# A change to a kernel

A Trainium2 kernel in raw Bass. Each change is traced through the code before it is run; then its result is given, and at the end why.

## The inputs

From the reference program:

~~~python
kernel_name = 'mk_sandwich_d1_jaxref_r8_d1d55c'
~~~

The reference program's inputs, by name, type and shape:

~~~text
L0_attn_x: float32 [4, 1024, 128]
L0_attn_W_dq: float32 [128, 32]
L0_attn_W_uq: float32 [32, 128]
L0_attn_W_dkv: float32 [128, 32]
L0_attn_W_uk: float32 [32, 128]
L0_attn_W_uv: float32 [32, 128]
L0_attn_W_o: float32 [128, 128]
L0_ffn_wqkv: float32 [2, 128, 1536]
L0_ffn_q_scale: float32 [2, 64]
L0_ffn_k_scale: float32 [2, 64]
L0_ffn_wo: float32 [2, 512, 128]
L0_ffn_ln_g: float32 [2, 128]
L0_ffn_ln_b: float32 [2, 128]
L0_ffn_w1: float32 [2, 128, 682]
L0_ffn_b1: float32 [2, 682]
L0_ffn_w2: float32 [2, 341, 128]
L0_ffn_b2: float32 [2, 128]
~~~

## The kernel

This version passes the check below. Parts that the changes do not touch are left out, as marked.

~~~python
import math
from contextlib import ExitStack
import numpy as np
import concourse.bass as bass
from concourse import mybir
F32 = mybir.dt.float32
BF16 = mybir.dt.bfloat16
ALU = mybir.AluOpType
ACT = mybir.ActivationFunctionType
AX = mybir.AxisListType
B, S, D = 4, 1024, 128
P = 128
NT = B * S // P
TB = S // P
NCH = NT // 4
# ... lines 16 to 29 left out
DEPTH, HEADS, DH, WIN = 2, 8, 64, 64
# ... lines 31 to 33 left out
HID = int(D * 4 * 2 / 3)
HC = 114
HCS = [HC, HC, HID - 2 * HC]
def ge(eng, sem, count):
    if isinstance(count, int) and count <= 0:
        return
    eng.wait_ge(sem, count)
def carry_wait(dve, sb):
    dve.memset(sb["spare"], 0.0)
def load_half(sp, io, sb, b, g, half):
    into = sb["stack_in"][half][g]
    q_src = io["q_parts"][b, half, g].rearrange("a d j n -> (a d) (j n)").unsqueeze(1).broadcast_to((3 * DK, 3, HG * 512))
    k_src = io["k_parts"][b, half, g].rearrange("d r j n -> (d r) (j n)").unsqueeze(0).broadcast_to((3, 3 * DK, HG * 512))
    sp.dma_start(sb["qs"][0:ROWS, g, half, :, :], q_src).then_inc(into, 16)
    sp.dma_start(sb["ks"][0:ROWS, g, half, :, :], k_src).then_inc(into, 16)
def load_group(sp, io, sb, b, g):
    for half in range(2):
        load_half(sp, io, sb, b, g, half)
def send_parts(sp, io, sb, c):
    pair, half, place, parts_out = c // 2, c % 2, c % PARTS, sb["parts_out"]
# ... lines 54 to 65 left out
    def tile(name, shape, dt=F32):
        nonlocal at
        t = nc.alloc_sbuf_tensor_at(name, shape, dt, offset=at)
        at += -(-math.prod(shape[1:]) * (2 if dt is BF16 else 4) // 32) * 32
        return t
    return tile
def project(nc, io, sb):
    with ExitStack() as ctx:
        tile = shelf(nc, sb["arena"] + PROB_AT)
        def sem(name):
            return ctx.enter_context(nc.semaphore(name))
# ... lines 77 to 88 left out
        psT = ctx.enter_context(nc.psum_tensor("p_psT", [P, 2, 512], F32))
# ... lines 90 to 92 left out
        x_in = [sem("x_first"), sem("x_second"), sem("x_third"), sem("x_fourth"), sem("x_rest")]
        w_in, shift_done = sem("w_in"), sem("shift_done")
        stats_done, mean_done, var_done, rstd_done = sem("stats_done"), sem("mean_done"), sem("var_done"), sem("rstd_done")
        xn_done, xnT_done, xnT_copied = sem("xn_done"), sem("xnT_done"), sem("xnT_copied")
        down_turned, down_copied, w_done = sem("down_turned"), sem("down_copied"), sem("w_done")
        qk_done, v_done, v_copied = sem("qk_done"), sem("v_done"), sem("v_copied")
        hi_done, rem1_done, mid_done, parts_done = sem("hi_done"), sem("rem1_done"), sem("mid_done"), sem("parts_done")
        parts_out = sb["parts_out"]
        ones_set, w_copied = sem("ones_set"), sem("w_copied")
# ... lines 102 to 161 left out
        def _(pool):
            pool.memset(sb["mhalf"], -0.5).then_inc(ones_set, 1)
            pool.memset(sb["eps"], EPS).then_inc(ones_set, 1)
            pool.memset(sb["v_flat"], 1.0).then_inc(ones_set, 1)
            def powers(c, par):
                pool.wait_ge(mean_done, c + 1)
                at_least(pool, xn_done, 0, c, -1)
                pool.tensor_tensor(ve[:, par, :], mv[:, par, :, 1], sb["eps"][:, 0:4], ALU.add).then_inc(var_done, 1)
                pool.wait_ge(var_done, c + 1)
                pool.tensor_tensor(rstd[:, par, :], ve[:, par, :], sb["mhalf"][:, 0:4], ALU.pow).then_inc(rstd_done, 1)
# ... lines 172 to 178 left out
        def _(dve):
            def mean(c, par):
                if c < 5:
                    dve.wait_ge(x_in[c], 16)
                for t in range(4):
                    i = dve.bn_stats(stats[:, par, t, :], sb["x"][:, c * 4 + t, :])
                i.then_inc(stats_done, 1)
                dve.wait_ge(stats_done, c + 1)
                at_least(dve, shift_done, 0, c, -1)
                at_least(dve, rstd_done, 0, c, -1)
                carry_wait(dve, sb)
                for t in range(4):
                    i = dve.bn_aggr(mv[:, par, t, :], stats[:, par, t, :])
                i.then_inc(mean_done, 1)
            def shifts(c, par):
                dve.wait_ge(rstd_done, c + 1)
                at_least(dve, xn_done, 0, c, -1)
                dve.scalar_tensor_tensor(out=shift[:, par, :], in0=mv[:, par, :, 0], scalar=-1.0, in1=rstd[:, par, :],
                                         op0=ALU.mult, op1=ALU.mult).then_inc(shift_done, 1)
            def remainder(c, par):
                for w in range(2):
                    dve.wait_ge(hi_done, 2 * c + w + 1)
                    dve.tensor_tensor(rem[:, par, w, :], psQK[:, w, :], parts[c % PARTS][:, w, 0, :], ALU.subtract).then_inc(rem1_done, 1)
            def low(c, par, w):
                place = c % PARTS
                dve.wait_ge(mid_done, 2 * c + w + 1)
                dve.tensor_tensor(parts[place][:, w, 2, :], rem[:, par, w, :], parts[place][:, w, 1, :], ALU.subtract).then_inc(parts_done, 1)
# ... lines 206 to 337 left out
def at_least(eng, sem, base, t, k):
    if isinstance(t, int) and t + k <= 0:
        return
    eng.wait_ge(sem, base + t + k)
W_PIECES = 4
W_LOADS = 16 * (1 + 2 * DEPTH + W_PIECES)
LATE_LOADS = 16 * (1 + DEPTH)
# ... lines 345 to 347 left out
def load_scales(sp, io, sb):
    for l in range(DEPTH):
        for w, name in ((0, "q_scale"), (1, "k_scale")):
            sp.dma_start(sb["scales"][:, l, w, :], io[name][l:l + 1, :].broadcast_to((P, DH))).then_inc(sb["w_in"], 16)
def load_qkv_piece(sp, io, sb, piece):
    n = DEPTH * 3 * INNER // W_PIECES
    l, first = piece * n // (3 * INNER), piece * n % (3 * INNER)
    sp.dma_start(sb["wqkv"][:, piece * n:(piece + 1) * n], io["wqkv"][l][:, first:first + n]).then_inc(sb["w_in"], 16)
def load_late_weights(sp, io, sb):
    loads = [(sb["mask_w"], io["c_mask_w"])]
    for l in range(DEPTH):
# ... lines 359 to 361 left out
def load_mlp_weights(nc, sp, io, sb, layer):
    w_in, w2, b1 = sb["f_in"], sb["w2"], sb["b1"]
    sp.dma_start(sb["w1"], io["w1"][layer]).then_inc(w_in, 16)
    w2_l = io["w2"][layer]
    sp.dma_start(w2[:, 0:2, :], w2_l[0:2 * HC, :].rearrange("(c p) n -> p c n", p=HC)).then_inc(w_in, 16)
    sp.dma_start(w2[0:HCS[2], 2, :], w2_l[2 * HC:HID, :]).then_inc(w_in, 16)
# ... lines 368 to 377 left out
def attend_and_layers(nc, io, sb):
    with ExitStack() as ctx:
        def early(name, shape, dt=F32):
            return ctx.enter_context(nc.sbuf_tensor(name, shape, dt))
        def sem(name):
            return ctx.enter_context(nc.semaphore(name))
# ... lines 384 to 397 left out
        wqkv = tile("w_wqkv", [P, DEPTH * 3 * INNER])
        v = [tile(f"w_v{r}_", [P, INNER]) for r in range(2)]
        scales = tile("w_scales", [P, DEPTH, 2, DH])
# ... lines 401 to 403 left out
        tile = shelf(nc, arena + QS_AT)
        cos, sin = tile("w_cos", [P, TB, 2, DH]), tile("w_sin", [P, TB, 2, DH])
        raw = tile("w_raw", [P, 2, 2 * INNER])
        wo, mask_w = tile("w_wo", [P, DEPTH * 4 * D]), tile("w_mask", [P, TB, P], BF16)
        v += [tile("w_v2_", [P, INNER])]
        w_prob = tile("w_prob", [P, 2, 2, 4, P])
        tile = shelf(nc, arena + KS_AT)
        t1, rot = tile("w_t1", [P, 2, 2 * INNER]), tile("w_rot", [P, 2, 2 * INNER])
        vb = [tile(f"w_vb{r}_", [P, INNER]) for r in range(4)]
        qT, w_oT = tile("w_qT", [P, 2, 4, P]), tile("w_oT", [P, 4, P])
        v += [tile("w_v3_", [P, INNER])]
        tile = shelf(nc, arena + V_AT)
        sq, t2 = tile("w_sq", [P, 2 * INNER]), tile("w_t2", [P, 2 * INNER])
        hT = [tile("w_hT0", [P, P + 1])] + hT
        tile = shelf(nc, arena + V_AT + 9216)
        w1, w2 = tile("f_w1", [P, 2 * HID]), tile("f_w2", [HC, 3, D])
        b1, b2 = tile("f_b1", [HC, 2, 3]), tile("f_b2", [P, D])
        lg, lb = tile("f_lg", [P, 1]), tile("f_lb", [P, 1])
        shift, carry_m = tile("f_shift", [P, P]), tile("f_carry", [P, P])
        f_stats, f_mv = tile("f_stats", [P, 2, 4, 2, 6]), tile("f_mv", [P, 2, 4, 2])
# ... lines 424 to 429 stand in the diff
        last = tile("f_last", [P, NCH + 1, WIN])
        ss, ssm, rn = early("w_ss", [P, 2, 16, 2]), early("w_ssm", [P, 2, 24]), early("w_rn", [P, 2, 24])
        bias = early("w_bias", [P, 2, HEADS])
        den, rden = early("w_den", [P, 2, HEADS]), early("w_rden", [P, 2, HEADS])
        spent = sb["o_tok"].rearrange("p t n -> p (t n)")
        act_t = spent[0:HC, 0:6 * 512].rearrange("p (r m n) -> p r m n", r=2, m=3)
        hn = spent[:, 6 * 512:8 * 512].rearrange("p (r t n) -> p r t n", r=2, t=4)
        yn = raw[:, :, :].rearrange("p r (t n) -> p r t n", n=D)[:, :, 0:4, :]
        sb["wqkv"], sb["scales"], sb["wo"], sb["mask_w"] = wqkv[:, :], scales[:, :, :, :], wo[:, :], mask_w[:, :, :]
        sb["w1"], sb["w2"], sb["b1"], sb["b2"] = w1[:, :], w2[:, :, :], b1[:, :, :], b2[:, :]
        sb["lg"], sb["lb"], sb["shift"], sb["carry_m"] = lg[:, :], lb[:, :], shift[:, :], carry_m[:, :]
        with ExitStack() as banks:
            psM = banks.enter_context(nc.psum_tensor("a_psM", [P, MRING, 512], F32))
            psE = banks.enter_context(nc.psum_tensor("a_psE", [P, NRING, 512], F32))
        psEb = psE[:, :, :].bitcast(BF16)
        psQK = ctx.enter_context(nc.psum_tensor("w_psQK", [P, 2, 512], F32))
        psT0 = ctx.enter_context(nc.psum_tensor("w_psT0_", [P, 512], F32))
        psV = ctx.enter_context(nc.psum_tensor("w_psV", [P, 512], F32))
        psS = ctx.enter_context(nc.psum_tensor("w_psS", [P, 2, 512], F32))
        psT1 = ctx.enter_context(nc.psum_tensor("w_psT1_", [P, 512], F32))
        psO = ctx.enter_context(nc.psum_tensor("psO", [P, 512], F32))
# ... lines 451 to 453 left out
        psY = [psT[1], psO[:, :]]
        stack_in, nm_in = sb["stack_in"], [sem("nm_in_a"), sem("nm_in_b")]
        m_ready, m_read = sem("m_ready"), sem("m_read")
        e_ready, e_read = sem("e_ready"), sem("e_read")
        masked, av_done, o_copied, rec_done = sem("masked"), sem("av_done"), sem("o_copied"), sem("rec_done")
        nm_merged, nm_step, nm_parts = sem("nm_merged"), sem("nm_step"), sem("nm_parts")
        m_o_done, m_o_copied = sem("m_o_done"), sem("m_o_copied")
        m_stats_done, m_mean_done = [sem("m_stats_a"), sem("m_stats_x")], [sem("m_mean_a"), sem("m_mean_x")]
        m_var_done, m_rstd_done = [sem("m_var_a"), sem("m_var_x")], [sem("m_rstd_a"), sem("m_rstd_x")]
        m_shift_done = [sem("m_shift_a"), sem("m_shift_x")]
        an_done, x1_done, xf_done = sem("m_an_done"), sem("m_x1_done"), sem("m_xf_done")
        w_in, late_in, tab_in, tables, zeroed = sb["w_in"], sb["late_in"], sem("w_tab_in"), sem("w_tables"), sem("w_zeroed")
        vb_in = [sem(f"w_vb_in{r}") for r in range(4)]
        xT_done, hT_copied, carried = sem("w_xT_done"), sem("w_hT_copied"), sem("w_carried")
        qk_done, v_done, sq_done, ss_done, ssm_done, rn_done = (sem("w_" + x) for x in ("qk_done", "v_done", "sq_done", "ss_done", "ssm_done", "rn_done"))
        v_copied, raw_done, t1_done, t2_done, rot_done, unit_done = (sem("w_" + x) for x in ("v_copied", "raw_done", "t1_done", "t2_done", "rot_done", "unit_done"))
        qkT_done, qT_copied, kT_copied = sem("w_qkT_done"), sem("w_qT_copied"), sem("w_kT_copied")
        s_done, bias_done, exp_done = sem("w_s_done"), sem("w_bias_done"), sem("w_exp_done")
        rden_done, prob_done = sem("w_rden_done"), sem("w_prob_done")
        pT_done, pT_copied = [sem("w_pT_done0"), sem("w_pT_done1")], [sem("w_pT_copied0"), sem("w_pT_copied1")]
        lav_done, oT_copied, y_done, xw_done = sem("w_av_done"), sem("w_oT_copied"), sem("w_y_done"), sem("w_xf_done")
        f_in, last_set = sb["f_in"], sem("f_last_set")
        shifted, f_stats_done, f_mean_done, f_var_done, f_rstd_done = (sem("f_" + x) for x in ("shifted", "stats_done", "mean_done", "var_done", "rstd_done"))
        hn_done, hnT_done, f_hT_done, u_done, gate_done, act_done = (sem("f_" + x) for x in ("hn_done", "hnT_done", "hT_done", "u_done", "gate_done", "act_done"))
# ... lines 478 to 483 stand in the diff
        GROUPS = range(NSTAGE * NGR)
        MIX_NORMS = (3, 7)
        def send_maxima(queue, s, half):
            queue.wait_ge(e_read, E_SLOT["n", s, half] + 1)
            cols = slice(512 * half, 512 * half + 512)
            queue.dma_start(qs[ROWS:KROWS, s % NG, half, :, :], nmT[:, s % 2, cols].unsqueeze(1).broadcast_to((NM, HG, 512))).then_inc(nm_in[half], 16)
        @block.sync
        def _(sp):
            def spread_v(T):
                r = T % 4
                sp.wait_ge(v_copied, T + 1)
                ge(sp, lav_done, 2 * T - 4)
                sp.dma_start(vb[r][WIN:P, :], v[r][0:WIN, :]).then_inc(vb_in[r], 16)
                sp.dma_start(vb[(r + 1) % 4][0:WIN, :], v[r][WIN:P, :]).then_inc(vb_in[r], 16)
            def load_tables():
                sp.dma_start(cos[:, :, :, :], io["c_cos"]).then_inc(tab_in, 16)
                sp.dma_start(sin[:, :, :, :], io["c_sin"]).then_inc(tab_in, 16)
            for c in (2, 3):
                send_parts(sp, io, sb, c)
            for half in range(2):
# ... lines 504 to 521 left out
                    load_output_weights(sp, io, sb)
                if 1 <= e < 3:
                    for c in (2 * e + 2, 2 * e + 3):
                        send_parts(sp, io, sb, c)
                if e == 3:
                    for place in range(PARTS):
                        sp.wait_ge(sb["parts_out"][place], 16 * 6 * (1 + (place < NCH - PARTS)))
                    load_scales(sp, io, sb)
                if 4 <= e < 4 + W_PIECES:
                    load_qkv_piece(sp, io, sb, e - 4)
            sp.wait_ge(av_done, (NSTAGE - 1) * NGR)
            load_late_weights(sp, io, sb)
            for half in range(2):
                sp.wait_ge(nm_in[half], 16 * NSTAGE)
            sp.wait_ge(zeroed, 4)
            for T in range(DEPTH * NT):
                if T > 0 and T % NT == 0:
                    sp.wait_ge(t1_done, T)
                    sp.wait_ge(t2_done, T)
                    load_tables()
                if T % NT == 8:
# ... lines 543 to 552 stand in the diff
                s, (i, j, kc) = u // NMU, MAX_UNITS[u % NMU]
                g, r = s % NG, max_slot(u)
                if u % NMU in (0, NM_A):
                    pe.wait_ge(stack_in[u % NMU // NM_A][g], 32 * (s // NG + 1))
                n = min(512, (i + 1) * P - 512 * kc)
                share = max_share(u)
                at = u % share * n
                if u % share == 0:
                    ge(pe, m_read, r - MRING + 1)
                if LEAD <= u < LEAD + 3 * FAST and u % 2 == 0:
                    pe.matmul(psM[:, m_bank(r), at:at + P], sb["ident"], sb["x"][:, 0, :], start=True, stop=True)
                mm = pe.matmul(psM[:, m_bank(r), at:at + n], qs[0:ROWS, g, i // 4, j, i % 4 * P:(i % 4 + 1) * P], ks[0:ROWS, g, kc, j, 0:n],
                               start=True, stop=True)
                if u % share == share - 1:
                    mm.then_inc(m_ready, 1)
            def score(G, j):
                e, (qc, kt) = G // NGR, EXP_GROUPS[G % NGR]
                g, r = e % NG, E_SLOT["s", G, j]
                q0 = max(512 * qc, kt * P)
                w = 512 * (qc + 1) - q0
                if kt == 0 and j == 0:
# ... lines 574 to 644 left out
            def turn_x(T):
                layer, t = T // NT, T % NT
                ge(pe, xm_done, NCH * (layer - 1) + t // 4 + 1)
# ... lines 648 to 658 left out
                pe.transpose(out, sb["xf"][:, T % NT, :], sb["ident"]).then_inc(xT_done, 1)
# ... lines 660 to 675 left out
            def turn_qk(T):
# ... lines 677 to 680 left out
                if layer > 0 and t == 0:
                    pe.wait_ge(xm_done, NCH * layer - 1)
# ... lines 683 to 718 left out
            def block_values(T, b):
                r = T % 4
                pe.wait_ge(pT_copied[b], T + 1)
                if b == 0:
                    if T == 0:
                        pe.wait_ge(m_o_copied, 3)
                    if T % NT == 0:
                        ge(pe, xm_done, T // NT * NCH)
# ... lines 727 to 779 left out
            def shift_half(C):
# ... lines 781 to 788 left out
                pe.matmul(h, shift[:, :], sb["xf"][:, 4 * c:4 * c + 4, WIN:D], start=True, stop=False, skip_group_check=True)
                pe.matmul(h[:, 0, :], carry_m[:, :], last[:, c, :], start=False, stop=False, skip_group_check=True)
                pe.matmul(h[:, 1:4, :], carry_m[:, :], sb["xf"][:, 4 * c:4 * c + 3, WIN:D], start=False, stop=True, skip_group_check=True).then_inc(shifted, 1)
# ... lines 792 to 799 left out
            def up(C):
                layer, c = C // NCH, C % NCH
                pe.wait_ge(f_hT_done, C + 1)
                n = 0
                for m in range(3):
                    for w in (1, 0):
                        if c == 0 and n < 2:
                            pe.wait_ge(exp_done, 2 * (layer + 1) * NT - 1 + n)
                        if c == 0 and n == 2:
                            pe.wait_ge(pT_copied[0], (layer + 1) * NT)
                        ge(pe, gate_done if (n - 3) % 2 == 0 else act_done, 3 * C + (n - 3) // 2 + 1)
                        M = HCS[m]
                        pe.matmul(psU[n % 3][0:M, :], w1[:, w * HID + m * HC:w * HID + m * HC + M], f_hT[:, C % 2, :],
                                  start=True, stop=True).then_inc(u_done, 1)
                        n += 1
            def down(C):
                layer, c = C // NCH, C % NCH
                p = C % 2
                pe.wait_ge(act_done, 3 * C + 3)
                ge(pe, xm_done, C - 1)
                if c == 0:
                    pe.wait_ge(pT_copied[1], (layer + 1) * NT)
                if c == 1:
                    pe.wait_ge(xw_done, (layer + 1) * NT)
                for t in range(4):
                    for m in range(3):
# ... lines 826 to 831 stand in the diff
                    pe.wait_ge(m_read, M_TAIL)
                    turn_x(0)
                if G == LAST_G - 11:
                    pe.wait_ge(w_in, W_LOADS)
                    turn_x(1)
                    project_qk(0, (0,))
                if G == LAST_G - 10:
                    project_qk(0, (1,))
                if G == LAST_G - 9:
                    project_v(0)
                if G == LAST_G - 6:
                    pe.wait_ge(m_read, M_TAIL + 1)
                    turn_x(2)
                    project_qk(1, (0,))
                if G == LAST_G - 5:
                    project_qk(1, (1,))
                if G == LAST_G - 4:
                    project_v(1)
                if G == LAST_G - 2:
                    pe.wait_ge(m_read, M_TAIL + 2)
# ... lines 852 to 889 left out
            for layer in range(DEPTH):
# ... lines 891 to 918 left out
                if layer + 1 < DEPTH:
# ... lines 920 to 933 left out
        def _(act):
# ... lines 935 to 986 left out
            def layers_input(b, h):
                act.wait_ge(m_shift_done[1], b + 1)
                for t in range(4):
                    n = TB * b + 4 * h + t
                    i = act.activation(sb["xf"][:, n, :], sb["x"][:, n, :], ACT.Identity, scale=rstd_of(1, b, h, t), bias=m_shift[:, 1, h, t:t + 1])
# ... lines 992 to 1080 left out
            def gelu(C, m):
                M = HCS[m]
                act.wait_ge(u_done, 6 * C + 2 * m + 1)
                ge(act, act_done, 3 * C + m - 2)
                act.activation(gate[0:M, m, :], psU[2 * m % 3][0:M, :], ACT.Gelu, bias=b1[0:M, 1, m:m + 1]).then_inc(gate_done, 1)
            def normal_y(c):
# ... lines 1087 to 1089 left out
                for t in range(4):
                    i = act.activation(yn[:, p, t, :], sb["xf"][:, 4 * c + t, :], ACT.Identity, scale=l_rstd[:, p, t:t + 1], bias=l_shift[:, p, t:t + 1])
# ... lines 1092 to 1110 left out
            copy_outputs(NSTAGE - 1, 1)
            squares(2)
            for layer in range(DEPTH):
                C0, T0 = layer * NCH, (layer + 1) * NT
                final = layer + 1 == DEPTH
                for s in range(1 if layer == 0 else 0, NT + 1):
                    window_slot(layer, s)
                act.wait_ge(f_in, (layer + 1) * MLP_LOADS)
                affine(C0)
                copy_pT(T0 - 1)
                affine(C0 + 1)
                for m in range(3):
                    gelu(C0, m)
                copy_oT(T0 - 1)
                for c in range(2, NCH):
                    affine(C0 + c)
                    for m in range(3):
                        gelu(C0 + c - 1, m)
                    if final and c >= 4:
                        normal_y(c - 4)
# ... lines 1131 to 1137 stand in the diff
                    copy_hT(T0 + 1)
                    copy_raw(T0)
                    gelu(C0 + NCH - 1, 0)
                    squares(T0)
                    gelu(C0 + NCH - 1, 1)
                    gelu(C0 + NCH - 1, 2)
        @block.gpsimd
        def _(pool):
            def mask(G):
                p = prob[G % NPROB][:, :, 0:P]
                pool.wait_ge(e_read, E_SLOT["s", G, HG - 1] + 1)
                pool.affine_select(p, p, [[0, HG], [1, P]], ALU.is_ge, 0.0, base=0, channel_multiplier=-1).then_inc(masked, 1)
            def cut_maxima(s, half):
                step = (2 * s + half) * 3
                tiles = slice(4 * half, 4 * half + 4)
                whole = nm[:, s % 2, 0, tiles, :].rearrange("p i j -> p (i j)")
                part = [nmp[:, s % 2, tiles, :, a].rearrange("p i j -> p (i j)") for a in range(3)]
                if half == 0:
                    pool.wait_ge(m_read, max_slot(s * NMU + NM_A - 1) + 1)
                else:
# ... lines 1158 to 1162 left out
                pool.tensor_tensor(nmr[:, half, :], whole, part[0], ALU.subtract).then_inc(nm_step, 1)
# ... lines 1164 to 1166 left out
                pool.tensor_tensor(part[2], nmr[:, half, :], part[1], ALU.subtract).then_inc(nm_parts, 1)
            def add_a(b, h):
                pool.wait_ge(an_done, 2 * b + h + 1)
                x = sb["x"][:, TB * b + 4 * h:TB * b + 4 * h + 4, :]
                pool.tensor_tensor(x, x, attn[:, h, :, :], ALU.add).then_inc(x1_done, 1)
            def powers_m(w, b):
# ... lines 1173 to 1175 left out
                pool.tensor_tensor(ve, var, sb["eps"][:, 0:8], ALU.add).then_inc(m_var_done[w], 1)
                pool.wait_ge(m_var_done[w], b + 1)
                pool.tensor_tensor(m_rstd[:, w, :, :].rearrange("p h t -> p (h t)"), ve, sb["mhalf"][:, 0:8], ALU.pow).then_inc(m_rstd_done[w], 1)
            def rotate(T):
# ... lines 1180 to 1182 left out
                for half in range(2):
                    for w in range(2):
                        tab = sin[:, T % TB, w, half * 32:half * 32 + 32].unsqueeze(1).broadcast_to((P, HEADS, 32))
                        i = pool.tensor_tensor(out[:, w, :, half, :], src[:, w, :, 1 - half, :], tab, ALU.mult)
# ... lines 1187 to 1190 left out
                pool.tensor_tensor(rot[:, T % 2, :], t1[:, T % 2, :], t2[:, :], ALU.add).then_inc(rot_done, 1)
            def norms(T):
# ... lines 1193 to 1199 left out
                pool.tensor_tensor(rn[:, T % 2, 0:n], ssm[:, T % 2, 0:n], sb["mhalf"][:, 0:n], ALU.pow).then_inc(rn_done, 1)
            def tables_of(layer):
                pool.wait_ge(tab_in, 32 * (layer + 1))
                for w in range(2):
                    sc = sb["scales"][:, layer:layer + 1, w, :].broadcast_to((P, TB, DH))
                    pool.tensor_tensor(cos[:, :, w, :], cos[:, :, w, :], sc, ALU.mult).then_inc(tables, 1)
                    for half in range(2):
                        sc = sb["scales"][:, layer:layer + 1, w, 32 - 32 * half:64 - 32 * half].broadcast_to((P, TB, 32))
                        part = slice(32 * half, 32 * half + 32)
                        pool.tensor_tensor(sin[:, :, w, part], sin[:, :, w, part], sc, ALU.mult).then_inc(tables, 1)
            def powers(C):
                p = C % 2
                pool.wait_ge(f_mean_done, C + 1)
                ge(pool, hn_done, C - 1)
                pool.tensor_tensor(f_ve[:, p, :], f_mv[:, p, :, 1], sb["eps"][:, 0:4], ALU.add).then_inc(f_var_done, 1)
                pool.wait_ge(f_var_done, C + 1)
                pool.tensor_tensor(f_rstd[:, p, :], f_ve[:, p, :], sb["mhalf"][:, 0:4], ALU.pow).then_inc(f_rstd_done, 1)
            def add_b2(C):
                c = C % NCH
                pool.wait_ge(hn_done, C + 1)
                xs = sb["xf"][:, 4 * c:4 * c + 4, :]
                pool.tensor_tensor(xs, xs, b2[:, :].unsqueeze(1).broadcast_to((P, 4, D)), ALU.add).then_inc(b2_added, 1)
            def powers_y(c):
                p = c % 2
                pool.wait_ge(l_mean_done, c + 1)
                ge(pool, yn_done, c - 1)
# ... lines 1226 to 1231 stand in the diff
                pool.tensor_tensor(xs, yn[:, c % 2, :, :], xs, ALU.add).then_inc(out_done, 1)
            cut_maxima(0, 0)
            cut_maxima(0, 1)
            for G in GROUPS:
                e, n = G // NGR, G % NGR
                qc, kt = EXP_GROUPS[n]
                if kt >= 4 * qc:
                    mask(G)
                if n == 2 and e + 1 < NSTAGE:
                    cut_maxima(e + 1, 0)
                if n == 9 and e + 1 < NSTAGE:
                    cut_maxima(e + 1, 1)
                for b in range(B - 1):
                    for h in range(2):
                        if project_group(b, 1) + 5 + 2 * h == G:
                            add_a(b, h)
                    for w in range(2):
                        if project_group(b, 1) + 2 + 12 * w == G:
                            powers_m(w, b)
                if G == LAST_G - 8:
# ... lines 1252 to 1254 left out
                if G == LAST_G:
                    norms(1)
            for layer in range(DEPTH):
                C0 = layer * NCH
                final = layer + 1 == DEPTH
                if layer > 0:
                    pool.wait_ge(tables, layer * 6 + 6)
                for T in range(layer * NT if layer > 0 else 2, layer * NT + NT):
                    norms(T)
                    rotate(T)
                pool.wait_ge(f_in, (layer + 1) * MLP_LOADS)
                for c in range(NCH):
                    powers(C0 + c)
                    if c > 0:
                        add_b2(C0 + c - 1)
                    if not final and c == 4:
                        tables_of(layer + 1)
                    if final and c >= 4:
                        powers_y(c - 4)
                    if final and c >= 5:
# ... lines 1275 to 1284 stand in the diff
            def maximum(u):
                s, (i, j, kc) = u // NMU, MAX_UNITS[u % NMU]
                r = max_slot(u)
                n = min(512, (i + 1) * P - 512 * kc)
                if s > 1 and u % NMU in (0, NM_A):
                    dve.wait_ge(nm_parts, 2 * (s - 2) + (u % NMU == NM_A) + 1)
                share = max_share(u)
                at = u % share * n
                if u % share == 0:
                    dve.wait_ge(m_ready, r + 1)
                scores, low = psM[:, m_bank(r), at:at + n], nm[:, s % 2, kc, i, j:j + 1]
                if kc == i // 4:
                    d = dve.tensor_tensor_reduce(scores, scores, sb["mask_q"][:, 512 - n:512], -1.0, -3.0 * NEG, ALU.add, ALU.min, low)
                else:
                    d = dve.tensor_reduce(low, scores, AX.X, ALU.max, negate=True)
                if u % share == share - 1:
                    d.then_inc(m_read, 1)
            def merge(s):
                dve.wait_ge(m_read, max_slot(s * NMU + NMU - 1) + 1)
                low = nm[:, s % 2, 0, 4:TB, :]
                dve.tensor_tensor(low, low, nm[:, s % 2, 1, 4:TB, :], ALU.min).then_inc(nm_merged, 1)
            def outputs(e, qc):
# ... lines 1307 to 1313 left out
                dve.tensor_tensor(out, ps[:, :, :, 0:DK], rec[:, qc, :, :].unsqueeze(3).broadcast_to((P, 4, HG, DK)), ALU.mult).then_inc(m_read, 1)
            def shift_m(w, b):
# ... lines 1316 to 1322 left out
                dve.scalar_tensor_tensor(out=m_shift[:, w, :, :], in0=m_mv[:, w, :, :, 0], scalar=-1.0, in1=rstd,
                                         op0=ALU.mult, op1=ALU.mult).then_inc(m_shift_done[w], 1)
            def moments_m(w, b, h, source):
                for t in range(4):
                    i = dve.bn_stats(m_stats[:, w, h, t, :], source(t))
# ... lines 1328 to 1330 left out
                carry_wait(dve, sb)
                for t in range(4):
                    i = dve.bn_aggr(m_mv[:, w, h, t, :], m_stats[:, w, h, t, :])
# ... lines 1334 to 1340 left out
            def add_a(b, h):
                dve.wait_ge(an_done, 2 * b + h + 1)
                x = sb["x"][:, TB * b + 4 * h:TB * b + 4 * h + 4, :]
                dve.tensor_tensor(x, x, attn[:, h, :, :], ALU.add).then_inc(x1_done, 1)
# ... lines 1345 to 1357 left out
            def carry(T):
# ... lines 1359 to 1361 left out
                dve.tensor_scalar(hT[p][WIN:P, 0:1], hT[1 - p][WIN:P, P:P + 1], sb["carry"][WIN:P, T % TB:T % TB + 1], None,
                                  ALU.mult).then_inc(carried, 1)
            def sums(T):
                dve.wait_ge(sq_done, T + 1)
                dve.tensor_reduce(ss[:, T % 2, :, 0], sq[:, :].rearrange("p (h d) -> p h d", d=DH), AX.X, ALU.add).then_inc(ss_done, 1)
                dve.wait_ge(ss_done, T + 1)
                ge(dve, rn_done, T - 1)
                if T in MIX_NORMS:
                    w = MIX_NORMS.index(T)
                    dve.wait_ge(m_mean_done[w], 2 * B)
                    dve.tensor_tensor(ssm[:, T % 2, 16:24].rearrange("p (h t) -> p h t", h=2), m_mv[:, w, :, :, 1],
                                      sb["eps"][:, 0:8].rearrange("p (h t) -> p h t", h=2), ALU.add).then_inc(m_var_done[w], 1)
                dve.tensor_reduce(ssm[:, T % 2, 0:16], ss[:, T % 2, :, :], AX.X, ALU.max).then_inc(ssm_done, 1)
            def cosines(T):
# ... lines 1376 to 1379 left out
                dve.tensor_tensor(t1[:, T % 2, :].rearrange("p (w h d) -> p w h d", w=2, d=DH), psQK[:, :, :].rearrange("p w (h d) -> p w h d", d=DH),
                                  cos[:, T % TB, :, :].unsqueeze(2).broadcast_to((P, 2, HEADS, DH)), ALU.mult).then_inc(t1_done, 1)
            def normalise(T):
# ... lines 1383 to 1385 left out
                dve.tensor_tensor(both, both, rn[:, T % 2, 0:16].unsqueeze(2).broadcast_to((P, 16, DH)), ALU.mult).then_inc(unit_done, 1)
# ... lines 1387 to 1399 left out
            def divide(T):
# ... lines 1401 to 1405 left out
                dve.tensor_tensor(pr, pr, rden[:, p, :].unsqueeze(2).broadcast_to((P, HEADS, P)), ALU.mult).then_inc(prob_done, 1)
            def residual(T):
                dve.wait_ge(y_done, T + 1)
                t = T % NT
                dve.tensor_tensor(sb["xf"][:, t, :], sb["xf"][:, t, :], psO[:, 0:P], ALU.add).then_inc(xw_done, 1)
# ... lines 1411 to 1446 left out
            def set_last(layer):
# ... lines 1448 to 1450 left out
                src = sb["xf"].rearrange("p (b u t) n -> p b u t n", b=B, u=2)[:, :, 0, 3, WIN:D]
                dst = last[:, 0:NCH, :].rearrange("p (b u) n -> p b u n", u=2)[:, :, 1, :]
                dve.tensor_copy(dst, src).then_inc(last_set, 1)
            def statistics(C):
                p, c = C % 2, C % NCH
                dve.wait_ge(shifted, C + 1)
                for t in range(4):
                    dve.bn_stats(f_stats[:, p, t, 0, :], sb["xf"][:, 4 * c + t, 0:WIN])
                    i = dve.bn_stats(f_stats[:, p, t, 1, :], psH[:, p, t * WIN:(t + 1) * WIN])
                i.then_inc(f_stats_done, 1)
                dve.wait_ge(f_stats_done, C + 1)
                carry_wait(dve, sb)
                for t in range(4):
                    i = dve.bn_aggr(f_mv[:, p, t, :], f_stats[:, p, t, :, :].rearrange("p a b -> p (a b)"))
                i.then_inc(f_mean_done, 1)
            def norm(C):
# ... lines 1467 to 1469 left out
                for t in range(4):
                    dve.tensor_scalar(hn[:, p, t, 0:WIN], sb["xf"][:, 4 * c + t, 0:WIN], f_mv[:, p, t, 0:1], f_rstd[:, p, t:t + 1], ALU.subtract, ALU.mult)
                    i = dve.tensor_scalar(hn[:, p, t, WIN:D], psH[:, p, t * WIN:(t + 1) * WIN], f_mv[:, p, t, 0:1], f_rstd[:, p, t:t + 1], ALU.subtract, ALU.mult)
                i.then_inc(hn_done, 1)
            def gated(C, m):
                p = C % 2
                M = HCS[m]
                dve.wait_ge(u_done, 6 * C + 2 * m + 2)
                dve.wait_ge(gate_done, 3 * C + m + 1)
                if m == 0:
                    ge(dve, m_done, C - 1)
                dve.scalar_tensor_tensor(out=act_t[0:M, p, m, :], in0=psU[(2 * m + 1) % 3][0:M, :], scalar=b1[0:M, 0, m:m + 1],
                                         in1=gate[0:M, m, :], op0=ALU.add, op1=ALU.mult).then_inc(act_done, 1)
            def residual_m(C):
                c = C % NCH
                xs = sb["xf"][:, 4 * c:4 * c + 4, :]
                dve.wait_ge(m_done, C + 1)
                dve.wait_ge(b2_added, C + 1)
                dve.tensor_tensor(xs, xs, psY[C % 2].rearrange("p (t n) -> p t n", t=4), ALU.add).then_inc(xm_done, 1)
            def moments_y(c):
                p = c % 2
                dve.wait_ge(xm_done, (DEPTH - 1) * NCH + c + 1)
                for t in range(4):
                    i = dve.bn_stats(l_stats[:, p, t, :], sb["xf"][:, 4 * c + t, :])
                i.then_inc(l_stats_done, 1)
                dve.wait_ge(l_stats_done, c + 1)
                ge(dve, l_shift_done, c - 1)
                carry_wait(dve, sb)
# ... lines 1498 to 1503 stand in the diff
                ge(dve, yn_done, c - 1)
                dve.scalar_tensor_tensor(out=l_shift[:, p, :], in0=l_mv[:, p, :, 0], scalar=-1.0, in1=l_rstd[:, p, :],
                                         op0=ALU.mult, op1=ALU.mult).then_inc(l_shift_done, 1)
            def copy_hT(T):
                dve.wait_ge(xT_done, T + 1)
                ge(dve, v_done, T - 1)
                ge(dve, carried, T)
                dve.tensor_copy(hT[T % 2][0:WIN, 0:P], psT[0][0:WIN, 0:P])
                dve.tensor_copy(hT[T % 2][WIN:P, 1:P + 1], psT[0][WIN:P, 0:P]).then_inc(hT_copied, 1)
            def copy_raw(T):
                dve.wait_ge(qk_done, 2 * T + 2)
                dve.tensor_copy(raw[:, T % 2, :].rearrange("p (w n) -> p w n", w=2), psQK[:, :, :]).then_inc(raw_done, 1)
            def squares(T):
                dve.wait_ge(raw_done, T + 1)
                ge(dve, ss_done, T)
                dve.tensor_tensor(sq[:, :], raw[:, T % 2, :], raw[:, T % 2, :], ALU.mult).then_inc(sq_done, 1)
            def copy_v(T):
                dve.wait_ge(v_done, T + 1)
                dve.tensor_copy(v[T][:, :], psV[:, :]).then_inc(v_copied, 1)
            def rotate(T):
# ... lines 1524 to 1526 left out
                for half in range(2):
                    for w in range(2):
                        tab = sin[:, T % TB, w, half * 32:half * 32 + 32].unsqueeze(1).broadcast_to((P, HEADS, 32))
                        i = dve.tensor_tensor(out[:, w, :, half, :], src[:, w, :, 1 - half, :], tab, ALU.mult)
# ... lines 1531 to 1533 left out
                dve.tensor_tensor(rot[:, T % 2, :], t1[:, T % 2, :], t2[:, :], ALU.add).then_inc(rot_done, 1)
            def scale_tables():
                dve.wait_ge(tab_in, 32)
                for w in range(2):
                    sc = sb["scales"][:, 0:1, w, :].broadcast_to((P, TB, DH))
                    dve.tensor_tensor(cos[:, :, w, :], cos[:, :, w, :], sc, ALU.mult).then_inc(tables, 1)
                    for half in range(2):
                        sc = sb["scales"][:, 0:1, w, 32 - 32 * half:64 - 32 * half].broadcast_to((P, TB, 32))
                        part = slice(32 * half, 32 * half + 32)
                        dve.tensor_tensor(sin[:, :, w, part], sin[:, :, w, part], sc, ALU.mult).then_inc(tables, 1)
# ... lines 1544 to 1593 left out
            for layer in range(DEPTH):
                C0, T0 = layer * NCH, (layer + 1) * NT
                final = layer + 1 == DEPTH
# ... lines 1597 to 1609 left out
                for m in range(3):
                    gated(C0, m)
                norm(C0 + 2)
                residual_m(C0)
                statistics(C0 + 3)
                residual(T0 - 1)
                for m in range(3):
                    gated(C0 + 1, m)
                norm(C0 + 3)
                for c in range(4, NCH + 1):
                    residual_m(C0 + c - 3)
                    if c < NCH:
                        statistics(C0 + c)
                    if final and c >= 5:
                        shift_y(c - 5)
                    for m in range(3):
                        gated(C0 + c - 2, m)
                    if c < NCH:
                        norm(C0 + c)
                    if final:
                        moments_y(c - 4)
# ... lines 1631 to 1645 stand in the diff
                    carry(T0 + 1)
                    cosines(T0)
                    gated(C0 + NCH - 1, 0)
                    sums(T0)
                    gated(C0 + NCH - 1, 1)
                    gated(C0 + NCH - 1, 2)
                    residual_m(C0 + NCH - 1)
def latent_attention_and_window_layers(nc, io):
    io["q_parts"] = nc.dram_tensor("q_parts", (B, 2, NG, 3, DK, HG, 512), BF16).ap()
    io["k_parts"] = nc.dram_tensor("k_parts", (B, 2, NG, DK, 3, HG, 512), BF16).ap()
    with ExitStack() as ctx:
        def tile(name, shape, dt=F32):
            return ctx.enter_context(nc.sbuf_tensor(name, shape, dt))
        sb = {
            "x": tile("x_sb", [P, NT, D])[:, :, :],
            "ident": tile("ident", [P, P])[:, :],
            "ident_b": tile("ident_b", [P, P], BF16)[:, :],
            "mhalf": tile("mhalf", [P, 24])[:, :],
            "eps": tile("eps", [P, 16])[:, :],
            "spare": tile("spare", [P, 1])[:, :],
# ... lines 1666 to 1670 left out
        sb["xf"] = tile("xf_sb", [P, NT, D])[:, :, :]
# ... lines 1672 to 1681 left out
        sb["w_in"], sb["late_in"] = ctx.enter_context(nc.semaphore("w_w_in")), ctx.enter_context(nc.semaphore("w_late_in"))
        sb["f_in"], sb["wo_in"] = ctx.enter_context(nc.semaphore("f_w_in")), ctx.enter_context(nc.semaphore("m_wo_in"))
        sb["parts_out"] = [ctx.enter_context(nc.semaphore(f"parts_out{par}")) for par in range(PARTS)]
        sb["stack_in"] = [[ctx.enter_context(nc.semaphore(f"stack_in{half}_{g}")) for g in range(NG)] for half in range(2)]
# ... lines 1686 to 1704 left out
    half = np.arange(0, DH, 2, dtype=f)
# ... lines 1706 to 1718 left out
_INS = {"x": "L0_attn_x", "W_dq": "L0_attn_W_dq", "W_uq": "L0_attn_W_uq", "W_dkv": "L0_attn_W_dkv",
        "W_uk": "L0_attn_W_uk", "W_uv": "L0_attn_W_uv", "W_o": "L0_attn_W_o", "wqkv": "L0_ffn_wqkv",
        "q_scale": "L0_ffn_q_scale", "k_scale": "L0_ffn_k_scale", "wo": "L0_ffn_wo", "ln_g": "L0_ffn_ln_g",
        "ln_b": "L0_ffn_ln_b", "w1": "L0_ffn_w1", "b1": "L0_ffn_b1", "w2": "L0_ffn_w2", "b2": "L0_ffn_b2"}
# ... lines 1723 to 1735 left out
~~~

## The check

Each version is built for the chip and then run in the instruction-level simulator with its race detector on. The run must end, and the outputs must be finite and agree with the reference within bounds. A version can fail by a data race, a semaphore race, a deadlock, NaN or inf, wrong values, a read of memory that it has not written, or a refusal by the build. The simulator fills memory that was never written with NaN and refuses most reads of bytes that still belong to an earlier tile. The race detector takes semaphore waits and drains, with what follows from them, as order. Queue order serves between TensorE's matmuls and transposes, except in the row-tile case below; on another engine it does not order a compute instruction's write after an earlier compute instruction's read, whatever the distance. It also counts as data races, when nothing orders them, two engines on one PSUM bank and 32-partition quadrant, reads included; two matmuls from different row tiles of one tiling mode into one bank and quadrant; and two Pool instructions in which different Q7 cores both read or both write the same 16 partitions, the cores being counted from each operand's start partition. A wait on an engine's compute instruction covers its earlier compute instructions. Most reads of SBUF or PSUM bytes last written under another tensor's name are refused, padding included.

## Change 1, to the kernel above

~~~diff
--- before.py
+++ after.py
@@ -424,6 +424,7 @@
         f_ve, f_rstd = tile("f_ve", [P, 2, 4]), tile("f_rstd", [P, 2, 4])
         l_stats, l_mv = tile("l_stats", [P, 2, 4, 6]), tile("l_mv", [P, 2, 4, 2])
         l_ve, l_rstd, l_shift = tile("l_ve", [P, 2, 4]), tile("l_rstd", [P, 2, 4]), tile("l_shift", [P, 2, 4])
+        end_stats, end_mv, end_ve, end_rstd = tile("end_stats", [P, 4, 6]), tile("end_mv", [P, 4, 2]), tile("end_ve", [P, 4]), tile("end_rstd", [P, 4])
         tile = shelf(nc, arena + PROB_AT)
         kT = tile("w_kT", [P, 2, 4, WIN + S])
         pT, f_hT = tile("w_pT", [P, 2, 4, P]), tile("f_hT", [P, 2, 512])
@@ -478,6 +479,7 @@
         m_done, b2_added, xm_done = sem("f_y_done"), sem("f_b2_added"), sem("f_xf_done")
         l_stats_done, l_mean_done, l_var_done, l_rstd_done, l_shift_done, yn_done, out_done = (sem("l_" + x) for x in ("stats_done", "mean_done", "var_done", "rstd_done", "shift_done", "yn_done", "y_done"))
         y_out = sem("l_y_out")
+        end_stats_done, end_mean_done, end_var_done, end_rstd_done, centred, half_done = (sem("end_" + x) for x in ("stats_done", "mean_done", "var_done", "rstd_done", "centred", "half_done"))
         MLP_LOADS = 16 * 14
         out_v = io["out"].rearrange("b (t p) c -> p (b t) c", p=P)
         block = ctx.enter_context(nc.Block())
@@ -543,10 +545,14 @@
                     ge(sp, xm_done, T // NT * NCH)
                     load_mlp_weights(nc, sp, io, sb, T // NT)
                 spread_v(T)
-            for c in range(NCH):
+            for c in range(NCH - 1):
                 sp.wait_ge(out_done, c + 1)
                 sp.dma_start(out_v[:, 4 * c:4 * c + 4, :], sb["x"][:, 4 * c:4 * c + 4, :]).then_inc(y_out, 16)
-            sp.wait_ge(y_out, 16 * NCH)
+            for half in range(2):
+                t0 = 4 * (NCH - 1) + 2 * half
+                sp.wait_ge(half_done, half + 1)
+                sp.dma_start(out_v[:, t0:t0 + 2, :], sb["x"][:, t0:t0 + 2, :]).then_inc(y_out, 16)
+            sp.wait_ge(y_out, 16 * (NCH + 1))
         @block.tensor
         def _(pe):
             def max_unit(u):
@@ -826,6 +832,8 @@
                         M = HCS[m]
                         i = pe.matmul(psY[p][:, t * P:(t + 1) * P], act_t[0:M, p, m, t * P:(t + 1) * P], w2[0:M, m, :],
                                       start=(m == 0), stop=(m == 2))
+                    if t == 1 and C == DEPTH * NCH - 1:
+                        i.then_inc(m_done, 1)
                 i.then_inc(m_done, 1)
             def window_head(G):
                 if G == LAST_G - 12:
@@ -1131,7 +1139,7 @@
                 if final:
                     for m in range(3):
                         gelu(C0 + NCH - 1, m)
-                    for c in range(NCH - 4, NCH):
+                    for c in range(NCH - 4, NCH - 1):
                         normal_y(c)
                 else:
                     copy_hT(T0)
@@ -1226,6 +1234,11 @@
                 pool.tensor_tensor(l_ve[:, p, :], l_mv[:, p, :, 1], sb["eps"][:, 0:4], ALU.add).then_inc(l_var_done, 1)
                 pool.wait_ge(l_var_done, c + 1)
                 pool.tensor_tensor(l_rstd[:, p, :], l_ve[:, p, :], sb["mhalf"][:, 0:4], ALU.pow).then_inc(l_rstd_done, 1)
+            def powers_end():
+                pool.wait_ge(end_mean_done, 1)
+                pool.tensor_tensor(end_ve[:, :], end_mv[:, :, 1], sb["eps"][:, 0:4], ALU.add).then_inc(end_var_done, 1)
+                pool.wait_ge(end_var_done, 1)
+                pool.tensor_tensor(end_rstd[:, :], end_ve[:, :], sb["mhalf"][:, 0:4], ALU.pow).then_inc(end_rstd_done, 1)
             def finish(c):
                 pool.wait_ge(yn_done, c + 1)
                 xs = sb["x"][:, 4 * c:4 * c + 4, :]
@@ -1275,10 +1288,11 @@
                         finish(c - 5)
                 add_b2(C0 + NCH - 1)
                 if final:
-                    for c in range(NCH - 4, NCH):
+                    for c in range(NCH - 4, NCH - 1):
                         powers_y(c)
                         finish(c - 1)
-                    finish(NCH - 1)
+                    powers_end()
+                    finish(NCH - 2)
         @block.vector
         def _(dve):
             dve.wait_ge(sb["const_in"], 48)
@@ -1498,6 +1512,38 @@
                 for t in range(4):
                     i = dve.bn_aggr(l_mv[:, p, t, :], l_stats[:, p, t, :])
                 i.then_inc(l_mean_done, 1)
+            def residual_end(half):
+                C, t0 = DEPTH * NCH - 1, 4 * (NCH - 1) + 2 * half
+                xs = sb["xf"][:, t0:t0 + 2, :]
+                dve.wait_ge(m_done, C + 1 + half)
+                dve.wait_ge(b2_added, C + 1)
+                dve.tensor_tensor(xs, xs, psY[C % 2][:, 256 * half:256 * half + 256].rearrange("p (t n) -> p t n", t=2), ALU.add).then_inc(xm_done, 1)
+            def statistics_end(half):
+                dve.wait_ge(xm_done, DEPTH * NCH + half)
+                for t in (2 * half, 2 * half + 1):
+                    i = dve.bn_stats(end_stats[:, t, :], sb["xf"][:, 4 * (NCH - 1) + t, :])
+                i.then_inc(end_stats_done, 1)
+            def aggregate_end():
+                dve.wait_ge(end_stats_done, 2)
+                carry_wait(dve, sb)
+                for t in range(4):
+                    i = dve.bn_aggr(end_mv[:, t, :], end_stats[:, t, :])
+                i.then_inc(end_mean_done, 1)
+            def centre_end():
+                dve.wait_ge(end_mean_done, 1)
+                for t in range(4):
+                    xs = sb["xf"][:, 4 * (NCH - 1) + t, :]
+                    i = dve.tensor_scalar(xs, xs, end_mv[:, t, 0:1], None, ALU.subtract)
+                i.then_inc(centred, 1)
+            def finish_end():
+                dve.wait_ge(centred, 1)
+                dve.wait_ge(end_rstd_done, 1)
+                for t in range(4):
+                    k = 4 * (NCH - 1) + t
+                    i = dve.scalar_tensor_tensor(out=sb["x"][:, k, :], in0=sb["xf"][:, k, :], scalar=end_rstd[:, t:t + 1],
+                                                 in1=sb["x"][:, k, :], op0=ALU.mult, op1=ALU.add)
+                    if t % 2 == 1:
+                        i.then_inc(half_done, 1)
             def shift_y(c):
                 p = c % 2
                 dve.wait_ge(l_rstd_done, c + 1)
@@ -1631,15 +1677,20 @@
                 if final:
                     residual_m(C0 + NCH - 2)
                     shift_y(NCH - 4)
-                    for m in range(3):
-                        gated(C0 + NCH - 1, m)
+                    gated(C0 + NCH - 1, 0)
                     moments_y(NCH - 3)
+                    gated(C0 + NCH - 1, 1)
+                    gated(C0 + NCH - 1, 2)
                     shift_y(NCH - 3)
                     moments_y(NCH - 2)
-                    residual_m(C0 + NCH - 1)
-                    moments_y(NCH - 1)
+                    residual_end(0)
+                    statistics_end(0)
                     shift_y(NCH - 2)
-                    shift_y(NCH - 1)
+                    residual_end(1)
+                    statistics_end(1)
+                    aggregate_end()
+                    centre_end()
+                    finish_end()
                 else:
                     carry(T0)
                     residual_m(C0 + NCH - 2)
~~~

### Trace

1. The hunks in order:
 - Four SBUF tiles `end_stats`, `end_mv`, `end_ve`, `end_rstd` are added on the `V_AT + 9216` shelf.
 - Six semaphores `end_*` are added (stats, mean, var, rstd, centred, half_done).
 - SP stores chunks 0..6 on `out_done`, then two halves of chunk 7 on `half_done`; the closing count is 16 * 9.
 - PE `down` gives `m_done` an extra increment after t == 1 for C == 15.
 - ACT `normal_y` runs only to chunk 6.
 - Pool gains `powers_end`; its tail calls `powers_y` 4..6, `finish` 3..5, `powers_end()`, `finish(6)`.
 - DVE gains `residual_end`, `statistics_end`, `aggregate_end`, `centre_end`, `finish_end`.
 - DVE's final tail is reordered around them.
 Here NT = 32, NCH = 8, DEPTH = 2, so the last chunk is C = 15.

2. Tiles. `end_stats` is 96 bytes per partition, `end_mv` 32, `end_ve` and `end_rstd` 16 rounded to 32, so 192 in all. The shelf's limit is in lines left out, and the growth is small, so no sum is formed. First writers: `bn_stats` fills `end_stats[:, 0..3]`, `bn_aggr` fills `end_mv`, and Pool fills `end_ve` and `end_rstd`, each under its own name and before its reader. Nothing is read unwritten.

3. SP counts. Do the stores meet their waits? `out_done` is raised by `finish`: chunks 0..2 in the Pool main loop (c = 5..7), 3..5 in the shortened tail, then `finish(6)`, making 7. The loop `range(NCH - 1)` waits for 1..7. `half_done` rises at t = 1 and t = 3, so 1 and 2 are reached. `y_out` receives 7 + 2 = 9 increments of 16, and `16 * (NCH + 1)` is 144. The store counts agree.

4. PE `down(15)`. Here `p = C % 2` = 1, and `psY = [psT[1], psO[:, :]]` makes the output `psO`. That tensor is declared `[P, 512], F32`: 512 * 4 = 2048 bytes per partition, one whole bank. For t = 0 and 1 the matmuls write columns 0..255. The `m == 2` matmul of t = 1 carries `i.then_inc(m_done, 1)`, taking the count from 15 to 16. For t = 2 and 3 six further matmuls write columns 256..511 of the same bank, and the last takes the count to 17. M is 128 output partitions (the columns of `act_t[..., t * P:(t + 1) * P]`), so all four quadrants are written.

5. DVE `residual_end(0)`. It waits `m_done >= C + 1 + half` = 16 and `b2_added >= 16`, then reads `psY[1][:, 0:256]`, that is `psO` columns 0..255, on all 128 partitions. Does anything order this read against the matmuls of t = 2 and 3?
 - `m_done >= 16` covers only the matmuls up to t = 1, m = 2.
 - `b2_added` comes from Pool `add_b2(15)`, which waits `hn_done >= 16`. That is a DVE norm, and it precedes `act_done` 48 and the matmuls, so it orders nothing after t = 1.
 - In the other direction PE's waits at the head of `down(15)` are `act_done >= 48` and `xm_done >= 14`. Neither follows `residual_end(0)`, which itself raises `xm_done` to 16. No wait is printed between t = 1 and t = 2.
 So the DVE read of `psO` and the TensorE writes of t = 2, 3 are unordered on the same bank and the same quadrants. The columns are disjoint, but the Trainium skill's page on PSUM states that two engines on one bank × quadrant collide whether they touch the same bytes or disjoint columns. It asks for guarding by bank and quadrant, not by address. The check counts the same pair as a data race.

6. Could the old form have had this? `residual_m(15)` waited for the one increment after t = 3, so the bank was finished. Only the split introduces the overlap. The second half, `residual_end(1)`, waits for 17 and finds the bank idle.

7. The additional count on `m_done`: can another wait be met early? The extra increment lies in the last C only, after 15 is reached. `gated` waits at most C - 1 = 14 and `residual_m(14)` waits 15. PE's increments come in program order, since matmuls complete in order. No semaphore ambiguity arises.

8. DVE tail. `residual_m(14)` raises `xm_done` to 15, and `moments_y(6)` waits 8 + 6 + 1 = 15. `residual_end(0)` gives 16, which `statistics_end(0)` awaits as `DEPTH * NCH + 0` = 16; the second half uses 17. `end_stats_done` reaches 2 before `aggregate_end` passes. `centre_end` waits `end_mean_done`, whose increment sits on the last `bn_aggr`, so the earlier `bn_stats` reads of `xf` are covered before the in-place write. `finish_end` waits `centred` and `end_rstd_done`. Within it each `x[:, k, :]` is read and written by one instruction at equal addresses, so no new hazard shows there.

9. Deadlock? `gated(15, 1)` after `moments_y(5)` needs `gate_done` 47, from `gelu(15, 1)`. ACT reaches that without `l_shift_done` 6, because `normal_y(4)` comes after the gelus. `moments_y(5)` waits `xm_done` 14, already met. `shift_y(5)` asks for `yn_done` 4, and `normal_y(0..3)` precede those gelus. `shift_y(6)` asks for 5, which `normal_y(4)` supplies once `shift_y(4)` has run. `powers_end` waits for DVE's aggregate, which does not wait on Pool's `finish(6)`. No cycle.

10. Values. `centre_end` subtracts the mean, and `finish_end` computes `(xf - mean) * rstd + x`, the same formula as `yn` plus `x`. Operands are legal: fp32 `[P, 1]` scalars, and one PSUM input in `residual_end`.

11. Weighing. Store counts, semaphore counts, values and progress close. The one fault is the unordered `psO` access of step 5: DVE reads after `m_done` 16 while PE still has six writes to that bank with no wait between. It holds on every schedule, as no semaphore path joins the two. The forecast is a data race as a PSUM bank conflict.

Verdict before the run: it fails with a data race (chance of passing: 4 in 100).

### Result

The version failed with a data race.

~~~text
PsumBankConflict: PSUM bank conflict (core 0): DVE READ(psO) and the earlier PE WRITE(psO) both use PSUM bank 7, partitions 0-31, and nothing orders them: the earlier instruction is PE instruction #6865 and engine DVE is only synchronized with PE instructions through #6859.
Prior Instruction I-11540 :  PE Matmult out=[dt.float32@psO_set+384:[[512, 128], [1, 128]]] in=[dt.float32@f_w2_710_set+256:[[384, 113], [1, 128]], dt.float32@o_tok_set+2944:[[4096, 113], [1, 128]]] start_tensor_calc=False stop_tensor_calc=True tile_size=(128, 128) tile_position=(0, 0)  update:S[f_y_done]++1
Current Instruction I-21843 : DVE TensorTensor wait:S[f_b2_added]>=16 out=[dt.float32@xf_sb_set+3584:[[4096, 128], [1, 256]]] in=[dt.float32@xf_sb_set+3584:[[4096, 128], [1, 256]], dt.float32@psO_set:[[512, 128], [1, 256]]] op=AluOpType.add  update:S[f_xf_done]++1
~~~

## Trying a fix

Step 5 found this fault: the DVE read of `psO` columns 0..255 at `m_done` 16 meets PE instruction #6865, whose output at `psO_set+384` is t = 3, while DVE is synchronized only through #6859. The second half needs another free bank, `psY[0]`, which keeps the early read.

~~~diff
--- before.py
+++ after.py
@@ -831,5 +831,5 @@
                     for m in range(3):
                         M = HCS[m]
-                        i = pe.matmul(psY[p][:, t * P:(t + 1) * P], act_t[0:M, p, m, t * P:(t + 1) * P], w2[0:M, m, :],
+                        i = pe.matmul(psY[(p + (t // 2 if C == DEPTH * NCH - 1 else 0)) % 2][:, t * P:(t + 1) * P], act_t[0:M, p, m, t * P:(t + 1) * P], w2[0:M, m, :],
                                       start=(m == 0), stop=(m == 2))
                     if t == 1 and C == DEPTH * NCH - 1:
@@ -1518,5 +1518,5 @@
                 dve.wait_ge(m_done, C + 1 + half)
                 dve.wait_ge(b2_added, C + 1)
-                dve.tensor_tensor(xs, xs, psY[C % 2][:, 256 * half:256 * half + 256].rearrange("p (t n) -> p t n", t=2), ALU.add).then_inc(xm_done, 1)
+                dve.tensor_tensor(xs, xs, psY[(C + half) % 2][:, 256 * half:256 * half + 256].rearrange("p (t n) -> p t n", t=2), ALU.add).then_inc(xm_done, 1)
             def statistics_end(half):
                 dve.wait_ge(xm_done, DEPTH * NCH + half)
~~~

While DVE reads `psO`, PE now writes t = 2 and 3 into `psT[1]`; DVE reads that bank only at `m_done` 17. The bank's previous reader, `residual_m(14)`, precedes `gated(15, 2)` on DVE, so PE's existing wait for `act_done` 48 covers it. Counts and space stay unchanged. The remaining risks are a left-out user of `psT[1]` and a fault in the new DVE tail that the first stop hid; both look small. Chance of passing: 88 in 100.

The patched version passed the check.

The run confirms that the two halves no longer collide; the patched version was not run on a chip. The patch cures the fault: t = 2 and 3 go to `psT[1]`, and no wait is added or part of the change given up. That `psT[1]` is a separate bank rests on a left-out line, and the pass agrees. A new bank was not the only cure: `residual_end(0)` could wait for `m_done` 17, giving up the overlap.

## Why change 1 failed

The rule is the one on the Trainium skill's PSUM page: two engines on one bank and 32-partition quadrant collide even at disjoint columns. Before the change `residual_m(15)` started only after the last matmul of the chunk, so the bank was finished when DVE read it. A chip would meet the fault if the accesses overlap in time: the page reports error 1004 and mostly wrong data in colliding reads.

The trace in hindsight. Steps 4 and 5 decided it, and both hold. Step 2 left the shelf's limit open because its lines are left out; the patched version keeps those tiles and passes, so space is settled for the check. The pass also bears out the deadlock and value checks of steps 8 to 10 in the simulator, with no wait added.

To carry over. When a change leaves PSUM accesses of two engines unordered, reads included, check that they lie in different banks or quadrants; disjoint columns do not separate them.
